# A change to a kernel

A Trainium2 kernel in raw Bass. Each change is traced through the code before it is run; then its result is given, and at the end why.

## The inputs

From the reference program:

~~~python
kernel_name = 'mk_decoder_postln_d1_seqx_r8_4dee4f'
~~~

The reference program's inputs, by name, type and shape:

~~~text
x: float32 [16, 56, 128]
ctx_768: float32 [16, 1500, 96]
L0_attn_in_proj_w: float32 [128, 288]
L0_attn_conv_w: float32 [4, 1, 288]
L0_attn_conv_b: float32 [288]
L0_attn_theta: float32 [1, 1, 32, 4, 4]
L0_attn_decay_slopes: float32 [28]
L0_attn_anchor_slopes: float32 [4]
L0_attn_score_scale: float32 [32]
L0_attn_deriv_logits: float32 [3]
L0_attn_norm_scale: float32 [32]
L0_attn_W_re: float32 [16, 4]
L0_attn_W_im: float32 [16, 4]
L0_attn_out_proj_w: float32 [128, 128]
L0_xattn_Wq: float32 [128, 128]
L0_xattn_bq: float32 [128]
L0_xattn_Wk: float32 [96, 128]
L0_xattn_bk: float32 [128]
L0_xattn_Wv: float32 [96, 128]
L0_xattn_bv: float32 [128]
L0_ffn_Wr: float32 [8, 128]
L0_ffn_br: float32 [8]
L0_ffn_W1: float32 [8, 512, 128]
L0_ffn_b1: float32 [8, 512]
L0_ffn_W2: float32 [8, 128, 512]
L0_ffn_b2: float32 [8, 128]
L0_ffn_gamma: float32 [128]
L0_ffn_beta: float32 [128]
~~~

## The kernel

This version passes the check below. Parts that the changes do not touch are left out, as marked.

~~~python
from contextlib import ExitStack
from math import log, pi, sqrt
import numpy as np
import concourse.bass as bass
from concourse import mybir
ALU = mybir.AluOpType
ACT = mybir.ActivationFunctionType
AX = mybir.AxisListType
F32 = mybir.dt.float32
F16 = mybir.dt.float16
I32 = mybir.dt.int32
U32 = mybir.dt.uint32
B, L, D = 16, 56, 128
# ... lines 14 to 16 left out
E, F = 8, 512
# ... lines 18 to 21 left out
PAIRS = B // 2
PT = 2 * L
PPH = PAIRS // HALVES
GAP = 64
GT = GAP + L
# ... lines 27 to 33 left out
XP = PAIRS - 1
TS = 128
REGION = -(-XP * PT // TS)
EXTRA = (2 * XP * PT - 2) // TS
TILES = E + EXTRA
ROWS = (E * REGION + 1) * TS
ROW = D + 2
# ... lines 41 to 43 left out
BIAS_ROWS = 40
GROUPS = (range(0, 2), range(2, 4), range(4, 5), range(5, 6), range(6, 7))
# ... lines 46 to 57 left out
SMALL = [("group_mask", D), ("ident", D), ("w_out", D), ("w_qT", D),
         ("b_q", 1), ("w_k", DC + 1), ("w_v", D), ("w_r", E), ("b_r", E), ("gamma", D), ("beta", D), ("iota", E),
         ("dest", 2 * XP), ("region", E), ("extra", EXTRA)]
HALF = [("before", PT), ("ident", 128), ("ones", TS), ("pick", E * TS)]
def places(names):
    at, n = {}, 0
    for name, width in names:
        at[name] = (n, n + width)
        n += width
    return at, n
class Own:
    def __init__(self, eng, sem):
        self.eng, self.sem, self.base, self.n = eng, sem, 0, 0
    def turn(self, base):
        self.base, self.n = base, 0
    def mark(self, ins):
        ins.then_inc(self.sem, 1)
        self.n += 1
        return self.base + self.n
    def need(self, value):
        self.eng.wait_ge(self.sem, value)
def decoder_kernel(nc, x_T, x_tok, ctx, ctx_T, first, conv_w, small, half, ones, bias, w_1, w_2, slots, ret, out):
    with ExitStack() as stack:
        def sb(name, shape, dt=F32):
            return stack.enter_context(nc.sbuf_tensor(name, shape, dt))
        def sem(name):
            return stack.enter_context(nc.semaphore(name))
        bank = stack.enter_context(nc.psum_tensor("bank", [128, 8, 512], F32))
# ... lines 86 to 90 left out
        def par(name, rows=128):
            a, b = at1[name] if name in at1 else at2[name]
            return (first_sb if name in at1 else small_sb)[0:rows, a:b]
        ident = par("ident")
# ... lines 95 to 107 left out
        x1 = sb("x1", [PT, PAIRS, D])
        rows_late = sb("rows_late", [128, 2 * PAIRS * D])
        x2 = rows_late[0:PT, 0:PAIRS * D].rearrange("p (i d) -> p i d", i=PAIRS)
        x2b = rows_late[0:PT, PAIRS * D:].rearrange("p (i d) -> p i d", i=PAIRS)
# ... lines 112 to 138 left out
        stat = sb("stat", [PT, PAIRS, 6])
        mv = sb("mv", [PT, PAIRS, 2])
        lnv = sb("lnv", [PT, PAIRS])
        rstd = sb("rstd", [PT, PAIRS])
# ... lines 143 to 156 left out
        before16, ident16, ones16 = (half_sb[:, at4[name][0]:at4[name][1]] for name in ("before", "ident", "ones"))
        before16 = before16[0:PT]
        pick = half_sb[:, at4["pick"][0]:at4["pick"][1]].rearrange("p (e t) -> p e t", e=E)
        rows = mix[0:PT].rearrange("p x c w -> p (x c w)")[:, 0:XP * 2 * ROW].rearrange("p (i w n) -> p i w n", i=XP, w=2)
# ... lines 161 to 168 left out
        slot_e = sb("slot_e", [PT, XP, E])
        slot_c = sb("slot_c", [PT, XP, 2, E])
        slot_i = sb("slot_i", [PT, XP, 2], I32)
# ... lines 172 to 183 left out
        got = ctxT_all[0:PT, TILES * ROW:TILES * ROW + 2 * XP * D].rearrange("p (i w d) -> p i w d", i=XP, w=2)
# ... lines 185 to 198 left out
        rank_at = [bank[0:PT, 7, 128 + 16 * n:128 + 16 * n + len(g) * E].rearrange("p (i e) -> p i e", e=E)
                   for n, g in enumerate(GROUPS)]
        total_at = bank[0:32, 3, 0:E]
        nmr = sb("nmr", [PT, PAIRS])
        rstd2 = sb("rstd2", [PT, PAIRS])
        acc = xtok
# ... lines 205 to 261 left out
        r_log, r_lg, r_top, r_idx = sem("logits_done"), sem("logits_read"), sem("top_two_found"), sem("top_two_indexed")
        r_sel, r_rank, r_rk = sem("choices_ready"), sem("ranks_done"), sem("ranks_read")
        r_diff, r_exp = sem("top_difference_ready"), sem("top_weights_ready")
        r_slot, r_wt = sem("slots_ready"), sem("route_weights_in_rows")
        r_dest, r_hi, r_row = sem("row_destinations_set"), sem("row_high_ready"), sem("rows_ready")
        r_scat = sem("rows_scattered")
        r_cnt, r_map = sem("expert_counts_done"), sem("tile_map_ready")
        r_chosen = sem("choices_compared")
        m_rw7 = sem("last_pair_weights_ready")
        t_x7h, t_x7 = sem("last_pair_high_ready"), sem("last_pair_split")
        t_ld = [sem(f"tile_loaded_{n}") for n in range(E)]
        t_T, t_xv, t_xa = sem("tile_turned"), sem("fixed_tile_turned_read"), sem("extra_tile_turned_read")
        t_stage = sem("extra_tile_weights_staged")
        t_h, t_hh, t_hl = sem("tile_hidden_done"), sem("tile_hidden_high"), sem("tile_hidden_low")
        t_o, t_os, t_acc = sem("tile_out_done"), sem("tile_out_weighted"), sem("last_pair_out_added")
        t_sc = [sem(f"tile_scattered_{n}") for n in range(OB)]
        g_ld = [sem(f"outs_returned_{q}") for q in range(4)]
        f_y = sem("sums_done")
# ... lines 280 to 286 stand in the diff
        Z_ORDER = [(0, VALUE), (0, SCORE), (1, VALUE), (1, SCORE), (0, GATE), (1, GATE)]
        Z = {cg: n for n, cg in enumerate(Z_ORDER)}
        Y_BANK, SS_BANK, O_BANK = (6, 7), (7, 6), (3, 7)
# ... lines 290 to 295 stand in the diff
            return sum(kind == "tile" for kind, _ in SEQUENCE[:n + 1])
        def at_tile(t):
            return SEQUENCE.index(("tile", t))
        THIRD_BANK = [6] + [3] * (PAIRS - 1)
        C_EPS, C_HALFPI, C_FACTOR, C_ONE, C_ROUTE = range(5)
        @block.sync
        def _(sp_):
            sp_.dma_start(first_sb[:], first).then_inc(s_in, 16)
            def taps(g):
                sp_.dma_start(convw_sb[:, g].rearrange("p k n -> p (k n)"),
                              conv_w[g * TAPS * D:(g + 1) * TAPS * D].partition_broadcast(128)).then_inc(s_cw[g], 16)
            taps(VALUE)
            def tokens(c):
                sp_.dma_start(xpad[:, c * HB:(c + 1) * HB], x_T[:, c * HB:(c + 1) * HB]).then_inc(s_xT[c], 16)
            tokens(0)
            taps(SCORE)
            tokens(1)
            taps(GATE)
            sp_.dma_start(small_sb[:], small).then_inc(s_par, 16)
            sp_.dma_start(xtok[:], x_tok).then_inc(s_xtok, 16)
            sp_.dma_start(ctxT_all[DC:DC + 1], ones).then_inc(s_ones, 16)
            def ctx_pair(i):
                s = i % SLOTS
                for j in range(2):
                    sp_.dma_start(ctxT_slot[0:DC, s, j, :], ctx_T[2 * i + j]).then_inc(s_ctxT[s], 16)
            def ctx_rows(i):
                s = i % SLOTS
                for j in range(2):
                    sp_.dma_start(ctx_slot[:, s, j],
                                  ctx[2 * i + j]).then_inc(s_ctx[s], 16)
            def load_w(which, e, s):
                src = (w_1, w_2)[which][e]
                sp_.dma_start(w_raw[:, s, which, :], src).then_inc(s_w[RAW * which + s], 16)
# ... lines 329 to 331 left out
            sp_.wait_ge(s_pat, 1)
            for n in range(E * REGION // PATTERN):
                sp_.dma_start(slots[n * PATTERN * TS:(n + 1) * PATTERN * TS].rearrange("(p r) w -> p (r w)", p=TS),
                              pattern.rearrange("p r w -> p (r w)")).then_inc(s_init, 16)
            sp_.dma_start(slots[E * REGION * TS:], pattern[:, 0, :]).then_inc(s_init, 16)
            sp_.dma_start(half_sb[:], half).then_inc(s_half, 16)
            sp_.wait_ge(s_z, 6)
            sp_.dma_start(bias_raw[0:BIAS_ROWS], bias).then_inc(s_bias, 16)
            sp_.wait_ge(a_s, 1)
            ctx_pair(SLOTS)
            sp_.wait_ge(s_init, 16 * (E * REGION // PATTERN + 1))
# ... lines 343 to 345 left out
            sp_.wait_ge(a_s, 2)
            ctx_pair(SLOTS + 1)
            for i in range(PAIRS - SLOTS):
                sp_.wait_ge(a_pv, i + 1)
                ctx_rows(i + SLOTS)
                if i + SLOTS + 2 < PAIRS:
                    sp_.wait_ge(a_s, i + 3)
                    ctx_pair(i + SLOTS + 2)
            for e in range(RAW, E):
                for which in range(2):
                    sp_.wait_ge(m_wl, 2 * (e - RAW) + which + 1)
                    load_w(which, e, e % RAW)
            sp_.wait_ge(r_scat, 16 * 2 * XP)
            for t in range(E):
                sp_.dma_start(xs[:, t, :], slots[t * REGION * TS:t * REGION * TS + TS]).then_inc(t_ld[t], 16)
            sp_.wait_ge(r_map, 1)
            for t in range(E, TILES):
                at = sp_.value_load(map_r[0:1, t - E:t - E + 1], min_val=0, max_val=E * REGION)
                sp_.wait_ge(t_ld[t % E], 16 * (t // E))
                sp_.dma_start(xs[:, t, :], slots[bass.ds(at * TS, TS)]).then_inc(t_ld[t % E], 16)
            for n in range(OB):
                sp_.wait_ge(t_sc[n], 16 * len(range(n, TILES, OB)))
# ... lines 368 to 378 stand in the diff
                for _ in range(n):
                    mm = pe.matmul(bank[:, to, 0:HW // 2], reset[:, 0:D], reset[:, 0:HW // 2], start=True,
                                   stop=True)
                return mm
            pe.wait_ge(s_warm, 1)
            keep_warm(7).then_inc(s_warm, 1)
            for c, g in Z_ORDER:
                if g == VALUE:
                    pe.wait_ge(s_xT[c], 16)
                pe.wait_ge(s_convw, (VALUE, SCORE, GATE).index(g) + 1)
                for k in range(TAPS):
                    mm = pe.matmul(bank[:, Z[c, g], 0:HW], w_conv[:, g, k, :],
                                   xpad[:, HB * c:HB * (c + 1), k:k + L], start=(k == 0), stop=(k == TAPS - 1))
                mm.then_inc(s_z, 1)
            def group_sums(c, n, ks=(0, 1)):
                pe.wait_ge(s_blk, 1)
                for k in ks:
                    pe.wait_ge(s_terms, 4 * c + 2 * n + k + 1)
# ... lines 397 to 401 left out
            def group_squares(c, first, last, done):
                pe.wait_ge(s_sq, done)
                for j in range(first, last):
                    mm = pe.matmul(bank[:, SS_BANK[c], 0:HW], par("group_mask"),
# ... lines 406 to 409 left out
            def project_out(c):
                pe.wait_ge(s_yg, c + 1)
                for j in range(PPH):
                    mm = pe.matmul(bank[0:PT, O_BANK[c], j * D:(j + 1) * D], y_gated[:, c, j * PT:(j + 1) * PT],
                                   par("w_out"), start=True, stop=True)
                mm.then_inc(s_o, 1)
            def turn_x1(n):
                pe.wait_ge(s_x1, n + 1)
                for j in X1_PARTS[n]:
                    k = j - X1_PARTS[n][0]
                    mm = pe.transpose(bank[:, T_BANK[n], k * PT:(k + 1) * PT], x1[:, j, :], ident[0:PT, 0:PT])
# ... lines 421 to 426 left out
            def scores(i):
# ... lines 428 to 430 left out
                for n in range(SB):
                    for j, rows in ((0, GAP), (1, L)):
                        at = i * PT + j * L
                        mm = pe.matmul(bank[j * GAP:j * GAP + rows, n, 0:SN], qk_all[:, at:at + rows],
                                       ctxT_slot[:, s, j, n * SN:(n + 1) * SN], start=True, stop=True)
                mm.then_inc(a_s, 1)
            def turn_weights(i, third):
                if third == 2 and THIRD_BANK[i] == 3:
                    pe.wait_ge(a_et, 2 * i + 1)
                to = (3, 4, THIRD_BANK[i])[third]
                for c in range(4 * third, 4 * third + 4):
                    mm = pe.transpose(bank[0:KP, to, (c % 4) * GT:(c % 4 + 1) * GT],
                                      exp_sb[i % 2][:, c * KP:(c + 1) * KP], ident[0:GT, 0:GT])
# ... lines 444 to 457 left out
            def turn_sum(i):
# ... lines 459 to 463 left out
                pe.transpose(bank[0:DC + 1, TURN_BANK, 256:256 + GT], u_sb[:], ident[0:GT, 0:GT]).then_inc(a_ut, 1)
            def values(i):
                pe.wait_ge(a_utsb, i + 1)
                pe.matmul(bank[0:PT, SUM_BANK, 128:128 + D], uT_sb[:], par("w_v", DC + 1), start=True,
                          stop=True).then_inc(a_r, 1)
            def turn_x2(i):
                pe.wait_ge(a_x2, i + 1)
                pe.wait_ge(a_utsb, i + 1)
                pe.transpose(bank[:, TURN_BANK, 384:384 + PT], x2[:, i, :], ident[0:PT, 0:PT]).then_inc(a_x2t, 1)
            def logits(i):
# ... lines 474 to 480 left out
                pe.matmul(logit_at[i], x2T[:, i % 2, :], par("w_r"), start=True, stop=True).then_inc(r_log, 1)
            def ranks(n):
                pairs = GROUPS[n]
                a, b = pairs[0], pairs[-1] + 1
                def before(j, start=False, stop=False):
                    to = max(a, j + 1)
                    return pe.matmul(rank_at[n][:, to - a:, :], ones16[0:PT, 0:PT],
                                     sel[:, j, :].unsqueeze(1).broadcast_to([PT, b - to, E]), start=start, stop=stop)
# ... lines 489 to 498 left out
            def totals():
                for j in range(XP):
                    mm = pe.matmul(total_at, ones16[0:PT, 0:32], sel[:, j, :], start=(j == 0), stop=(j == XP - 1))
# ... lines 502 to 563 left out
            pe.matmul(bank[:, 7, 0:DC + 1], par("w_qT"), par("w_k"), start=True, stop=True)
            pe.matmul(bank[0:DC + 1, 7, 128:129], par("w_k"), par("b_q"), start=True, stop=True).then_inc(a_wqk, 1)
# ... lines 566 to 614 left out
            def hidden(n):
# ... lines 616 to 628 left out
                for f in range(FC):
                    to = bank[:, n % 3, f * TS:f * TS + cols]
                    at = slice(f * 128, (f + 1) * 128)
                    pe.matmul(to, b1_hl[:, at], b[:, 0:cols], start=True, stop=False)
                    for m, (part, half) in enumerate(((0, 0), (0, 1), (1, 0))):
                        mm = pe.matmul(to, w[:, 0, part, at], x[:, half, 0:cols], start=False, stop=(m == 2))
                mm.then_inc(t_h, 1)
            def outs(n):
# ... lines 637 to 639 left out
                to = bank[0:cols, 4 + n % 3, 0:D]
                if n >= 3:
                    if pairs_done(n - 3):
                        pe.wait_ge(t_acc, pairs_done(n - 3))
                    if tiles_done(n - 3):
                        pe.wait_ge(t_os, tiles_done(n - 3))
                pe.matmul(to, b[:, 0:cols], b2_hl[:], start=True, stop=False)
                for h_, part, done in ((hh, 0, t_hh), (hh, 1, t_hh), (hl, 0, t_hl)):
                    pe.wait_ge(done, n + 1)
                    for f in range(FC):
                        mm = pe.matmul(to, h_[:, n % 3, f, 0:cols], w[:, 1, part, f * D:(f + 1) * D], start=False,
                                       stop=(h_ is hl and f == FC - 1))
                mm.then_inc(t_o, 1)
            pe.wait_ge(s_half, 16)
            pe.wait_ge(s_blo, 1)
            keep_warm(1, 0)
            hidden(0)
            for n in range(len(SEQUENCE)):
                if n == HEAD - 1:
                    turn_tile(0)
                    turn_tile(1)
                elif HEAD <= n < HEAD + TILES - 2:
                    turn_tile(n + 2 - HEAD)
# ... lines 663 to 678 stand in the diff
            act.preload_act_table_set("natural_log_exp_and_others")
            act.wait_ge(s_sd, 1)
            nc.scalar.activation(sp[:, 1:2], sp[:, 0:1], ACT.Exp, scale=-1.0).then_inc(s_sp, 1)
            nc.scalar.activation(dsm[:, 4:7], dsm[:, 0:3], ACT.Exp).then_inc(s_sp, 1)
            act.wait_ge(s_sp, 1)
            act.wait_ge(s_cst, 1)
            nc.scalar.activation(sp[:, 2:3], sp[:, 1:2], ACT.Ln, bias=cst[:, C_ONE:C_ONE + 1]).then_inc(s_sp, 1)
            act.wait_ge(s_sd, 2)
            nc.scalar.activation(time_w[:], par("dist"), ACT.Exp, scale=sp[:, 3:4]).then_inc(s_sp, 1)
            act.wait_ge(s_in, 16)
            def read_values(c):
                act.wait_ge(s_z, Z[c, VALUE] + 1)
                nc.scalar.activation(xv[:, c, :], bank[:, Z[c, VALUE], 0:HW], ACT.Identity,
                                     bias=par("conv_b")[:, 0:1]).then_inc(s_xv, 1)
            def read_scores(c):
                act.wait_ge(s_z, Z[c, SCORE] + 1)
                act.wait_ge(s_sd, 3)
                nc.scalar.activation(sc[:, c, :], bank[:, Z[c, SCORE], 0:HW], ACT.Identity, bias=sbias[:],
                                     scale=par("score_scale")).then_inc(s_sc, 1)
# ... lines 698 to 700 left out
            def read_gates(c):
                act.wait_ge(s_z, Z[c, GATE] + 1)
                nc.scalar.activation(gate[:, c, :], bank[:, Z[c, GATE], 0:HW], ACT.Silu,
                                     bias=par("conv_b")[:, 1:2]).then_inc(s_gate, 1)
            def angles(c):
                act.wait_ge(s_xv, c + 1)
                for k in range(2):
                    for m in (2 * k, 2 * k + 1):
                        ins = nc.scalar.activation(ph[c][:, m, :], xv[:, c, :], ACT.Identity, scale=theta_t[:, m:m + 1])
                    ins.then_inc(s_angle, 1)
            def cosines(c):
                for k in range(2):
                    m = slice(2 * k, 2 * k + 2)
# ... lines 714 to 716 left out
                    nc.scalar.activation(pc[c][:, m, :], pc[c][:, m, :], ACT.Sin, scale=-TURN,
                                         bias=cst[:, C_HALFPI:C_HALFPI + 1]).then_inc(s_cos, 1)
            def sines(c):
                for k in range(2):
                    m = slice(2 * k, 2 * k + 2)
                    nc.scalar.activation(ph[c][:, m, :], ph[c][:, m, :], ACT.Sin, scale=TURN).then_inc(s_sin, 1)
            def square(c, first, last):
# ... lines 724 to 727 left out
                w = slice(first * HW, last * HW)
                nc.scalar.activation(sums[:, w], sums[:, w], ACT.Square).then_inc(s_sq, 1)
            def factor(c):
                act.wait_ge(s_v, c + 1)
                a = own.mark(nc.scalar.activation(sc[:, c, :], sc[:, c, :], ACT.Ln, scale=2.0 ** -V_DOWN))
                own.need(a)
                nc.scalar.activation(sc[:, c, :], sc[:, c, :], ACT.Exp, scale=-0.5,
                                     bias=cst[:, C_FACTOR:C_FACTOR + 1]).then_inc(s_f, 1)
            def inv_std(own_, var, tmp, to, done):
                a = own_.mark(nc.scalar.activation(tmp, var, ACT.Ln, bias=cst[0:PT, C_EPS:C_EPS + 1]))
                own_.need(a)
                nc.scalar.activation(to, tmp, ACT.Exp, scale=-0.5).then_inc(done, 1)
            def mix_inv_std(n):
                w = slice(X1_PARTS[n][0], X1_PARTS[n][-1] + 1)
                act.wait_ge(s_var, n + 1)
                inv_std(own, mv[:, w, 1], lnv[:, w], rstd[:, w], s_rstd)
# ... lines 744 to 747 left out
            def folded_query_weights():
                act.wait_ge(a_wqk, 1)
                nc.scalar.copy(w_qk[:], bank[:, 7, 0:DC + 1]).then_inc(a_wqksb, 1)
                nc.scalar.activation(qkbias[:], bank[0:DC + 1, 7, 128:129], ACT.Copy, scale=1.0 / sqrt(D)
                                     ).then_inc(a_wqksb, 1)
            def queried_keys(n):
                act.wait_ge(a_qk, n + 1)
                a, b = X1_PARTS[n][0] * PT, (X1_PARTS[n][-1] + 1) * PT
                nc.scalar.activation(qk_all[:, a:b], bank[0:DC + 1, QK_BANK[n], 0:b - a], ACT.Identity,
                                     bias=qkbias[:], scale=1.0 / sqrt(D)).then_inc(a_qksb, 1)
            loop = Own(act, loop_a)
            def weights_exp(i):
                s = i % 2
                act.wait_ge(a_max, i + 1)
                nc.scalar.activation(exp_sb[s].rearrange("q (n k) -> q n k", n=SB), bank[0:GT, 0:SB, 0:SN], ACT.Exp,
                                     bias=neg_max[0:GT, :], accum_out=den[:, s:s + 1]).then_inc(a_exp, 1)
# ... lines 764 to 775 left out
            def route_weights(n):
                w = slice(GROUPS[n][0], GROUPS[n][-1] + 1)
# ... lines 778 to 780 left out
                a = own.mark(nc.scalar.activation(tsm[:, 2, w], tsm[:, 1, w], ACT.Ln, bias=cst[0:PT, C_ONE:C_ONE + 1]))
                own.need(a)
                act.wait_ge(r_dest, 1)
                nc.scalar.activation(rows[:, w, 0, D], tsm[:, 2, w], ACT.Exp, scale=-1.0,
                                     bias=cst[0:PT, C_ROUTE:C_ROUTE + 1]).then_inc(r_exp, 1)
            def bias_high():
                act.wait_ge(s_bias, 16)
                act.wait_ge(s_bz, 1)
                nc.scalar.activation(b1_hl[0:BIAS_ROWS], bias_raw[0:BIAS_ROWS, 0:F], ACT.Copy)
                nc.scalar.activation(b2_hl[0:BIAS_ROWS], bias_raw[0:BIAS_ROWS, F:], ACT.Copy, scale=WS
                                     ).then_inc(s_bhi, 1)
            def last_weights():
                act.wait_ge(r_diff, PAIRS - 2)
                a = own.mark(nc.scalar.activation(tsm[:, 1, XP:], tsm[:, 0, XP:], ACT.Exp))
                own.need(a)
                a = own.mark(nc.scalar.activation(tsm[:, 2, XP:], tsm[:, 1, XP:], ACT.Ln,
                                                  bias=cst[0:PT, C_ONE:C_ONE + 1]))
                own.need(a)
                nc.scalar.activation(tsm[:, 3, XP:], tsm[:, 2, XP:], ACT.Exp, scale=-1.0,
                                     bias=cst[0:PT, C_ROUTE:C_ROUTE + 1]).then_inc(r_exp, 1)
            def high_rows(i):
                act.wait_ge(r_dest, 1)
                act.wait_ge(a_x2, i + 1)
                nc.scalar.activation(rows16[:, i, :, 0:D], x2[:, i, :].unsqueeze(1).broadcast_to([PT, 2, D]),
                                     ACT.Copy).then_inc(r_hi, 1)
            def split_high(which, e):
# ... lines 807 to 810 left out
                if e < 6:
                    a = own.mark(nc.scalar.activation(raw, raw, ACT.Copy, scale=WS))
                    own.need(a)
                nc.scalar.activation(home16[:, e, which, 0, :], raw, ACT.Copy, scale=1.0 if e < 6 else WS
# ... lines 815 to 886 left out
            nc.scalar.copy(x7[:, 0, :], x2T[:, XP % 2, :]).then_inc(t_x7h, 1)
# ... lines 888 to 898 left out
            def turned_tile(t):
                act.wait_ge(t_T, t + 1)
                act.wait_ge(t_h, at_tile(t - 3) + 1)
                nc.scalar.copy(xT[:, t % 3].rearrange("p w t -> p (w t)"), turn16[t % 2][:, 0:2 * TS]).then_inc(t_xa, 1)
            def weighted(n):
                t = SEQUENCE[n][1]
                act.wait_ge(t_o, n + 1)
                if t >= OB:
                    act.wait_ge(t_sc[t % OB], 16 * (t // OB))
                nc.scalar.activation(out_st[:, t % OB, :], bank[:, 4 + n % 3, 0:D], ACT.Copy,
                                     scale=xs[:, t, D:D + 1]).then_inc(t_os, 1)
            hidden_high(0)
            for n in range(len(SEQUENCE)):
                if HEAD <= n + 2 < HEAD + TILES and SEQUENCE[n + 2][1] >= E:
                    turned_tile(SEQUENCE[n + 2][1])
                if n + 1 < len(SEQUENCE):
                    hidden_high(n + 1)
                if n in (0, 1):
                    split_high(0, 6 + n)
# ... lines 918 to 946 stand in the diff
            V = nc.vector
            V.memset(reset[:, 0:HW], 1.0).then_inc(s_warm, 1)
            own.mark(V.memset(reset[:, HW:], 1.0))
            V.memset(u_sb[:, DC:], 1.0)
            V.memset(cst[:, C_EPS:C_EPS + 1], LN_EPS)
            V.memset(cst[:, C_HALFPI:C_HALFPI + 1], pi / 2)
            V.memset(cst[:, C_FACTOR:C_FACTOR + 1], -0.5 * V_DOWN * log(2.0))
            V.memset(cst[:, C_ROUTE:C_ROUTE + 1], -2.0 * log(WS))
            V.memset(ones8[:], 1.0)
            V.memset(cst[:, C_ONE:C_ONE + 1], 1.0).then_inc(s_cst, 1)
            def fold(g):
                dve.wait_ge(s_cw[g], 16)
                V.tensor_tensor(w_conv[:, g], par("w_in")[:, g * D:(g + 1) * D].unsqueeze(1)
                                .broadcast_to([128, TAPS, D]), convw_sb[:, g], ALU.mult).then_inc(s_convw, 1)
            dve.wait_ge(s_in, 16)
            fold(VALUE)
            own.mark(V.scalar_tensor_tensor(sp[:, 0:1], par("slope"), -1.0, par("slope"), ALU.mult, ALU.max))
            a = own.mark(V.tensor_reduce(dsm[:, 3:4], par("deriv"), AX.X, ALU.max))
            own.need(a)
            V.tensor_scalar(dsm[:, 0:3], par("deriv"), dsm[:, 3:4], None, ALU.subtract).then_inc(s_sd, 1)
            own.mark(V.tensor_scalar(theta_t[:], par("theta"), 1.0 / (2 * pi), None, ALU.mult))
            dve.wait_ge(s_sp, 3)
            a = own.mark(V.scalar_tensor_tensor(sp[:, 3:4], par("slope"), 0.0, sp[:, 2:3], ALU.max, ALU.add))
            own.need(a)
            V.tensor_scalar(sp[:, 3:4], sp[:, 3:4], -1.0, None, ALU.mult).then_inc(s_sd, 1)
            V.tensor_tensor(sbias[:], par("conv_b")[:, 2:3], par("score_scale"), ALU.mult).then_inc(s_sd, 1)
            a = own.mark(V.tensor_reduce(dsm[:, 7:8], dsm[:, 4:7], AX.X, ALU.add))
# ... lines 974 to 984 left out
            W = M * HW
# ... lines 986 to 988 left out
            def polynomial(c):
                a = own.mark(V.tensor_scalar(poly[c], xv[:, c, :], dsm[:, 11:12], dsm[:, 9:10], ALU.mult, ALU.add))
                own.need(a)
                own.mark(V.tensor_tensor(poly[c], poly[c], xv[:, c, :], ALU.mult))
            def weights(c):
# ... lines 994 to 1000 left out
                V.scalar_tensor_tensor(poly[c], poly[c], dsm[:, 8:9], pw, ALU.add, ALU.mult).then_inc(s_poly, 1)
            def phases(c, k, between=None):
# ... lines 1003 to 1005 left out
                a = own.mark(V.tensor_scalar(whole, part_, MAGIC, -MAGIC, ALU.add, ALU.add))
# ... lines 1007 to 1009 left out
                V.tensor_tensor(part_, part_, whole, ALU.subtract).then_inc(s_phase, 1)
# ... lines 1011 to 1019 left out
            def sin_terms(c, k):
# ... lines 1021 to 1023 left out
                at = W + k * W2
                V.tensor_tensor(terms[:, at:at + W2].rearrange("p (m w) -> p m w", m=2),
                                ph[c][:, 2 * k:2 * k + 2, :],
                                poly[c].unsqueeze(1).broadcast_to([128, 2, HW]), ALU.mult).then_inc(s_terms, 1)
            def scan(at, k):
                w = slice(at + k * W2, at + (k + 1) * W2)
                return V.tensor_tensor_scan(sums[:, w], reset[:, 0:W2], terms[:, w], 0.0, ALU.mult, ALU.add)
# ... lines 1031 to 1035 left out
            def scan_weights():
                return own.mark(V.tensor_tensor_scan(sums[:, 2 * W:2 * W + HW], reset[:, 0:HW],
                                                     terms[:, 2 * W:2 * W + HW], 0.0, ALU.mult, ALU.add))
# ... lines 1039 to 1043 left out
            def scan_y(c):
                dve.wait_ge(s_y, 2 * c + 2)
                V.tensor_tensor_scan(y_gated[:, c, :], reset[:, 0:HW], bank[:, Y_BANK[c], 0:HW], 0.0, ALU.mult,
                                     ALU.add).then_inc(s_ys, 1)
# ... lines 1048 to 1053 left out
            def variance(c):
                dve.wait_ge(s_ss, c + 1)
                own.need(dens[c])
                V.scalar_tensor_tensor(sc[:, c, :], bank[:, SS_BANK[c], 0:HW], 1.0 / (2 * H * M), sc[:, c, :],
                                       ALU.mult, ALU.add).then_inc(s_v, 1)
# ... lines 1059 to 1065 left out
            def mixed(c):
                w = slice(c * PPH, (c + 1) * PPH)
                dve.wait_ge(s_o, c + 1)
                return own.mark(V.tensor_tensor(x1[:, w, :], bank[0:PT, O_BANK[c], 0:PPH * D]
                                                .rearrange("p (j d) -> p j d", j=PPH), xtok[:, w, :], ALU.add))
            def mixed_stats(n, summed):
                own.need(summed)
                for j in X1_PARTS[n]:
                    a = own.mark(V.bn_stats(stat[:, j, :], x1[:, j, :]))
                own.need(a)
                for j in X1_PARTS[n]:
                    ins = V.bn_aggr(mv[:, j, :], stat[:, j, :])
                ins.then_inc(s_var, 1)
            def mixed_norm(n):
                dve.wait_ge(s_rstd, n + 1)
                for j in X1_PARTS[n]:
                    ins = V.tensor_scalar(x1[:, j, :], x1[:, j, :], mv[:, j, 0:1], rstd[:, j:j + 1],
                                          ALU.subtract, ALU.mult)
                ins.then_inc(s_x1, 1)
            def group_weights():
                a = own.mark(V.tensor_tensor(w_rin[:], par("w_ri").rearrange("p (j h) -> p j h", j=2 * M),
                                             par("norm_scale").unsqueeze(2).broadcast_to([128, 2 * M, H]), ALU.mult))
                own.need(a)
                V.tensor_tensor(w_blk[:].rearrange("p j (k h) -> p j k h", k=K),
                                w_rin[:].unsqueeze(2).broadcast_to([128, 2 * M, K, H]),
                                par("group_of").unsqueeze(1).unsqueeze(3).broadcast_to([128, 2 * M, K, H]), ALU.mult
# ... lines 1092 to 1116 left out
            summed = mixed(0)
            mixed_stats(0, summed)
            cos_terms(1, 1)
            mixed_norm(0)
            mixed_stats(1, summed)
# ... lines 1122 to 1135 left out
            def logit_read(a, b):
                dve.wait_ge(r_log, b)
                V.tensor_tensor(logit[:, a:b, :], bank[0:PT, 7, a * E:b * E].rearrange("p (i e) -> p i e", e=E),
                                par("b_r", PT).unsqueeze(1).broadcast_to([PT, b - a, E]), ALU.add).then_inc(r_lg, b - a)
            def top_two(a, b):
                w = slice(a, b)
# ... lines 1142 to 1145 left out
                V.tensor_tensor(tsm[:, 0, w], top[:, w, 1], top[:, w, 0], ALU.subtract).then_inc(r_diff, 1)
                for i in range(a, b):
                    V.max_index(topi[:, i, :], top[:, i, :], logit[:, i, :]).then_inc(r_idx, 1)
            def choose(a, b):
                w = slice(a, b)
                dve.wait_ge(r_idx, b)
                V.tensor_tensor(chosen[:, w], par("iota", PT).unsqueeze(1).unsqueeze(1).broadcast_to([PT, b - a, 2, E]),
                                topi[:, w, 0:2].unsqueeze(3).broadcast_to([PT, b - a, 2, E]), ALU.is_equal
                                ).then_inc(r_chosen, 1)
            def select(n):
# ... lines 1156 to 1158 left out
                V.tensor_tensor(sel[:, a:b], chosen[:, a:b, 0], chosen[:, a:b, 1], ALU.add).then_inc(r_sel, 1)
            def place(n):
                pairs = GROUPS[n]
                a, b = pairs[0], pairs[-1] + 1
                w = slice(a, b)
                dve.wait_ge(r_rank, n + 1)
                V.tensor_tensor(slot_e[:, w], rank_at[n], par("region", PT).unsqueeze(1)
                                .broadcast_to([PT, b - a, E]), ALU.add).then_inc(r_rk, 1)
# ... lines 1167 to 1171 left out
            def tile_map():
                extras = par("extra", 1)
# ... lines 1174 to 1177 left out
                m = own.mark(V.tensor_scalar(counts[:, 0, :], total_at[0:1], -(TS / 2 + 0.5), 1.0 / TS, ALU.add,
                                             ALU.mult))
                own.need(m)
                m = own.mark(V.tensor_scalar(counts[:, 1, :], counts[:, 0, :], MAGIC, -MAGIC, ALU.add, ALU.add))
# ... lines 1182 to 1184 left out
                m = own.mark(V.tensor_tensor_scan(counts[:, 2, :], ones8[:], counts[:, 0, :], 0.0, ALU.mult, ALU.add))
# ... lines 1186 to 1188 left out
                own.mark(V.tensor_reduce(mapf[:, 0, :], ge[:], AX.X, ALU.add))
                m = own.mark(V.tensor_tensor(ge_n[:], ge[:], by_expert(0), ALU.mult))
                own.need(m)
                m = own.mark(V.tensor_reduce(mapf[:, 1, :], ge_n[:], AX.X, ALU.add))
                own.need(m)
                own.mark(V.tensor_scalar(map_e[:], mapf[:, 0, :], float(E - 1), None, ALU.min))
                m = own.mark(V.scalar_tensor_tensor(mapf[:, 2, :], extras, 1.0, mapf[:, 1, :], ALU.add, ALU.subtract))
                own.need(m)
                m = own.mark(V.scalar_tensor_tensor(mapf[:, 3, :], mapf[:, 0, :], float(REGION), mapf[:, 2, :],
                                                    ALU.mult, ALU.add))
# ... lines 1199 to 1215 left out
            def attended(i, between=None):
                dve.wait_ge(a_r, i + 1)
                V.tensor_tensor(res[:], bank[0:PT, SUM_BANK, 128:128 + D], x1[:, i, :], ALU.add).then_inc(a_vr, 1)
                dve.wait_ge(a_vr, i + 1)
                a = loop.mark(V.bn_stats(attend_stat[:], res[:]))
                loop.need(a)
                V.tensor_copy(carrier[:, 0:1], cst[:, 0:1])
                V.bn_aggr(attend_mv[:], attend_stat[:]).then_inc(a_res, 1)
# ... lines 1224 to 1226 left out
                V.tensor_scalar(x2[:, i, :], res[:], attend_mv[:, 0:1], attend_rstd[:], ALU.subtract,
# ... lines 1228 to 1252 left out
            def bias_low():
                low = slice(32, BIAS_ROWS)
                dve.wait_ge(s_bhi, 1)
                V.tensor_tensor(b1_hl[low], bias_raw[low, 0:F], b1_hl[low], ALU.subtract)
                V.scalar_tensor_tensor(b2_hl[low], bias_raw[low, F:], WS, b2_hl[low], ALU.mult, ALU.subtract
# ... lines 1258 to 1287 left out
            def last_turn():
# ... lines 1289 to 1306 left out
                V.tensor_tensor(x7[:, 1, :], x2T[:, XP % 2, :], x7[:, 0, :], ALU.subtract).then_inc(t_x7, 1)
# ... lines 1308 to 1314 left out
            def last_route():
                logit_read(XP, PAIRS)
                top_two(XP, PAIRS)
                choose(XP, PAIRS)
                dve.wait_ge(r_chosen, len(GROUPS) + 1)
                dve.wait_ge(r_exp, len(GROUPS) + 1)
                own.mark(V.tensor_scalar(rw7[:, 0, :], chosen[:, XP, 0], tsm[:, 3, XP:], None, ALU.mult))
                m = own.mark(V.tensor_scalar(rw7[:, 1, :], chosen[:, XP, 1], tsm[:, 3, XP:], tsm[:, 1, XP:], ALU.mult,
                                             ALU.mult))
                own.need(m)
                V.tensor_tensor(rw7[:, 2, :], rw7[:, 0, :], rw7[:, 1, :], ALU.add).then_inc(m_rw7, 1)
# ... lines 1326 to 1330 left out
            def hidden_low(n):
# ... lines 1332 to 1336 left out
                V.scalar_tensor_tensor(hl[:, n % 3, :, 0:cols], bank[:, n % 3, :].rearrange("p (f t) -> p f t", f=FC)
                                       [:, :, 0:cols], 0.0, hh[:, n % 3, :, 0:cols], ALU.max, ALU.subtract
# ... lines 1339 to 1346 left out
            def split_low(which, e):
                dve.wait_ge(m_wl, 2 * e + which)
                dve.wait_ge(m_wh, 2 * e + which + 1)
                V.scalar_tensor_tensor(home16[:, e, which, 1, :], w_raw[:, e % RAW, which, :], WS,
                                       home16[:, e, which, 0, :], ALU.mult, ALU.subtract).then_inc(m_wl, 1)
            def pair_out(n):
# ... lines 1353 to 1356 left out
                else:
                    dve.wait_ge(t_acc, e)
                V.scalar_tensor_tensor(acc[:, XP, :], bank[0:PT, 4 + n % 3, 0:D], rw7[:, 2, e:e + 1],
                                       acc[:, XP, :] if e else x2[:, XP, :], ALU.mult, ALU.add).then_inc(t_acc, 1)
# ... lines 1361 to 1364 left out
                if k == 0:
                    dve.wait_ge(r_map, 1)
                expert.append(dve.value_load(map_e[0:1, k:k + 1], min_val=0, max_val=E - 1))
            for n in range(len(SEQUENCE)):
                if n == HEAD - 1:
                    turned_tile(0)
                    turned_tile(1)
                elif HEAD <= n < HEAD + E - 2:
                    turned_tile(n + 2 - HEAD)
                if n + 1 < len(SEQUENCE):
                    hidden_low(n + 1)
                if SEQUENCE[n][0] == "pair":
                    pair_out(n)
                if 2 <= n < 6:
                    split_low(n % 2, 5 + n // 2)
                for k in range(2 * n, 2 * n + 2) if n < 2 else range(n + 2, n + 3) if n + 2 < EXTRA else ():
                    expert_of_extra(k)
                if n == HEAD + E - 3:
# ... lines 1383 to 1436 stand in the diff
            G.memset(pattern, 0.0).then_inc(s_pat0, 1)
            pool.wait_ge(s_pat0, 1)
            G.memset(pattern[:, :, D + 1:].bitcast(U32), NOWHERE).then_inc(s_pat, 1)
            G.memset(b1_hl[:], 0.0)
            G.memset(b2_hl[:], 0.0).then_inc(s_bz, 1)
            def low_rows(i):
                pool.wait_ge(r_hi, i + 1)
                G.tensor_tensor(rows16[:, i, :, D:2 * D], x2[:, i, :].unsqueeze(1).broadcast_to([PT, 2, D]),
                                rows16[:, i, :, 0:D], ALU.subtract).then_inc(r_row, 1)
            def plus_beta(i):
                pool.wait_ge(a_x2, i + 1)
                G.tensor_tensor(x2b[:, i, :], x2[:, i, :], par("beta", PT), ALU.add).then_inc(m_x2b, 1)
            def split_low(which, e):
                pool.wait_ge(m_wh, 2 * e + which + 1)
                G.tensor_tensor(home16[:, e, which, 1, :], w_raw[:, e % RAW, which, :], home16[:, e, which, 0, :],
                                ALU.subtract).then_inc(m_wl, 1)
            def second_weights(n):
                w = slice(GROUPS[n][0], GROUPS[n][-1] + 1)
# ... lines 1455 to 1465 left out
            G.tensor_tensor(sums[:, 0:2 * HW], sums[:, 0:2 * HW], sums[:, 2 * HW:4 * HW], ALU.add).then_inc(s_fold, 1)
            pool.wait_ge(s_o, 2)
            G.tensor_copy(rows_u[:, :, :, D + 1], par("dest", PT).rearrange("p (i w) -> p i w", i=XP)).then_inc(r_dest, 1)
# ... lines 1469 to 1514 left out
            for t in range(TILES):
                pool.wait_ge(t_os, t + 1)
                G.indirect_dma_start(ret[:], bass.IndirectOffsetOnAxis(ap=xs_u[:, t, D + 1:D + 2], axis=0),
                                     out_st[:, t % OB, :], None, bounds_check=2 * XP * PT - 1, oob_is_err=False
                                     ).then_inc(t_sc[t % OB], 16)
    return nc
def kernel(x, ctx_768, L0_attn_in_proj_w, L0_attn_conv_w, L0_attn_conv_b, L0_attn_theta, L0_attn_decay_slopes,
# ... lines 1522 to 1531 left out
    def pad(a):
        a = f32(a)
        return np.concatenate([a, np.zeros((128 - a.shape[0], a.shape[1]), a.dtype)])
# ... lines 1535 to 1542 left out
    small = {
# ... lines 1544 to 1554 left out
        "ident": np.eye(128, dtype=np.float32),
# ... lines 1556 to 1562 left out
        "gamma": rows(L0_ffn_gamma),
        "beta": rows(L0_ffn_beta),
        "iota": rows(np.arange(E, dtype=np.float32)),
        "dest": (np.arange(128)[:, None] * 2 * XP + np.arange(2 * XP)[None]).astype(np.float32),
# ... lines 1567 to 1569 left out
    half = {
        "before": np.triu(np.ones((128, PT)), 1),
        "ident": np.eye(128),
# ... lines 1573 to 1575 left out
    bias = np.zeros((BIAS_ROWS, F + D), np.float32)
    for at in (0, 32):
        bias[at:at + E] = np.concatenate([f32(L0_ffn_b1), f32(L0_ffn_b2)], axis=1)
    ctx = f32(ctx_768)
    arrays = {
# ... lines 1581 to 1589 left out
        "bias": bias,
# ... lines 1591 to 1595 left out
    args = [nc.dram_tensor(name, a.shape, mybir.dt.from_np(a.dtype), kind="ExternalInput").ap()
# ... lines 1597 to 1599 left out
    ret = nc.dram_tensor("ret", (2 * XP * PT, D), F32, kind="Internal").ap()
# ... lines 1601 to 1603 left out
~~~

## The check

Each version is built for the chip and then run in the instruction-level simulator with its race detector on. The run must end, and the outputs must be finite and agree with the reference within bounds. A version can fail by a data race, a semaphore race, a deadlock, NaN or inf, wrong values, a read of memory that it has not written, or a refusal by the build. The simulator fills memory that was never written with NaN and refuses most reads of bytes that still belong to an earlier tile.

## Change 1, to the kernel above

~~~diff
--- before.py
+++ after.py
@@ -280,7 +280,8 @@
         m_x2b = sem("x2_plus_beta_ready")
         f_var, f_rstd = sem("first_variance_ready"), sem("first_rstd_ready")
         f_var2, f_rstd2 = sem("last_variance_ready"), sem("last_rstd_ready")
-        f_bias, f_out = sem("final_bias_ready"), sem("final_ready")
+        f_bias, f_out, f_outv = sem("final_bias_ready"), sem("final_ready"), sem("vector_final_ready")
+        f_cent, f_scaled, f_sum = sem("first_centred"), sem("first_scaled"), sem("first_sum_done")
         s_store = sem("stored")
         block = stack.enter_context(nc.Block())
         VALUE, GATE, SCORE = range(3)
@@ -290,6 +291,7 @@
         X1_PARTS = (range(0, 1), range(1, PPH), range(PPH, PAIRS))
         T_BANK, QK_BANK = (4, 3, 7), (6, 5, 7)
         SUM_BANK, TURN_BANK = 5, 6
+        SUM_AT, NORM_AT = (3, 7, 0, 1), (2, 5, 6, 4)
         def pairs_done(n):
             return sum(kind == "pair" for kind, _ in SEQUENCE[:n + 1])
         def tiles_done(n):
@@ -368,11 +370,12 @@
             for q in range(4):
                 w = slice(2 * q, min(2 * q + 2, XP))
                 sp_.dma_start(got[:, w], ret.rearrange("(p i w) d -> p i w d", p=PT, i=XP)[:, w]).then_inc(g_ld[q], 16)
-            for q in range(4):
-                sp_.wait_ge(f_out, q + 1)
-                w = slice(2 * q, 2 * q + 2)
+            for n, w in enumerate((slice(XP, PAIRS), slice(0, 2), slice(2, 4), slice(4, 6), slice(6, XP))):
+                sp_.wait_ge(f_outv, n + 1)
+                if 1 <= n < 4:
+                    sp_.wait_ge(f_out, n)
                 sp_.dma_start(out[:, w, :], x1[:, w, :]).then_inc(s_store, 16)
-            sp_.wait_ge(s_store, 16 * 4)
+            sp_.wait_ge(s_store, 16 * 5)
         @block.tensor
         def _(pe):
             def keep_warm(n, to=O_BANK[0]):
@@ -663,16 +666,31 @@
                 if n + 1 < len(SEQUENCE):
                     hidden(n + 1)
                 outs(n)
-            SUM_AT = (3, 7, 0, 1)
-            def summed(q, rows_, width, start=False, stop=False):
-                return pe.matmul(bank[0:PT, SUM_AT[q], 0:width], ident[0:PT, 0:PT], rows_, start=start, stop=stop)
+            def added(to, rows_, start=False, stop=False):
+                width = rows_.shape[1] * D
+                return pe.matmul(bank[0:PT, to, 0:width], ident[0:PT, 0:PT], rows_, start=start, stop=stop)
+            def returns(q):
+                w = slice(2 * q, min(2 * q + 2, XP))
+                added(SUM_AT[q], x2[:, w, :], start=True)
+                pe.wait_ge(g_ld[q], 16)
+                added(SUM_AT[q], got[:, w, 0, :])
+                added(SUM_AT[q], got[:, w, 1, :], stop=True).then_inc(f_y, 1)
+            def with_x2(q):
+                w = slice(2 * q, min(2 * q + 2, XP))
+                added(NORM_AT[q], x2b[:, w, :], start=True)
+                pe.wait_ge(f_scaled, q + 1)
+                added(NORM_AT[q], acc[:, w, :], stop=True).then_inc(f_sum, 1)
             pe.wait_ge(t_hl, len(SEQUENCE))
-            for q in range(4):
-                w = slice(2 * q, min(2 * q + 2, XP))
-                summed(q, x2[:, w, :], (w.stop - w.start) * D, start=True)
-                pe.wait_ge(g_ld[q], 16)
-                summed(q, got[:, w, 0, :], (w.stop - w.start) * D)
-                summed(q, got[:, w, 1, :], (w.stop - w.start) * D, stop=True).then_inc(f_y, 1)
+            pe.wait_ge(t_acc, E)
+            pe.wait_ge(m_x2b, PAIRS)
+            returns(0)
+            returns(1)
+            returns(2)
+            with_x2(0)
+            returns(3)
+            with_x2(1)
+            with_x2(2)
+            with_x2(3)
         @block.scalar
         def _(act):
             own = Own(act, own_a)
@@ -918,29 +936,38 @@
                     split_high(1, 6 + n)
                 if SEQUENCE[n][0] == "tile":
                     weighted(n)
-            def final_inv_std(q, second):
-                w = slice(2 * q, 2 * q + 2)
-                act.wait_ge(f_var2 if second else f_var, q + 1)
+            def final_inv_std(n, second):
+                w = slice(XP, PAIRS) if n == 0 else slice(2 * n - 2, min(2 * n, XP))
+                act.wait_ge(f_var2 if second else f_var, n + 1)
                 inv_std(own, mv[:, w, 1], lnv[:, w], rstd2[:, w] if second else rstd[:, w],
                         f_rstd2 if second else f_rstd)
+            def scaled(q):
+                act.wait_ge(f_cent, q + 1)
+                for j in range(2 * q, min(2 * q + 2, XP)):
+                    ins = nc.scalar.activation(acc[:, j, :], acc[:, j, :], ACT.Copy, scale=rstd[:, j:j + 1])
+                ins.then_inc(f_scaled, 1)
             def final_norm(q):
                 act.wait_ge(f_bias, q + 1)
-                for j in (2 * q, 2 * q + 1):
-                    ins = nc.scalar.activation(x1[:, j, :], acc[:, j, :], ACT.Identity, bias=nmr[:, j:j + 1],
-                                               scale=rstd2[:, j:j + 1])
-                ins.then_inc(f_out, 1)
+                j = 2 * q + 1
+                nc.scalar.activation(x1[:, j, :], bank[0:PT, NORM_AT[q], D:2 * D], ACT.Identity, bias=nmr[:, j:j + 1],
+                                     scale=rstd2[:, j:j + 1]).then_inc(f_out, 1)
             final_inv_std(0, False)
+            final_inv_std(0, True)
             final_inv_std(1, False)
-            final_inv_std(0, True)
+            scaled(0)
             final_inv_std(2, False)
-            final_norm(0)
+            scaled(1)
             final_inv_std(1, True)
             final_inv_std(3, False)
+            scaled(2)
+            final_norm(0)
+            final_inv_std(2, True)
+            final_inv_std(4, False)
+            scaled(3)
             final_norm(1)
-            final_inv_std(2, True)
+            final_inv_std(3, True)
             final_norm(2)
-            final_inv_std(3, True)
-            final_norm(3)
+            final_inv_std(4, True)
         @block.vector
         def _(dve):
             own = Own(dve, own_v)
@@ -1383,54 +1410,65 @@
                     dve.wait_ge(m_wl, 2 * E)
                 if HEAD + E - 3 <= n < HEAD + TILES - 3:
                     staged(n - (HEAD + E - 3))
-            def summed_at(j):
-                if j == XP:
-                    return acc[:, j, :]
-                return bank[0:PT, (3, 7, 0, 1)[j // 2], (j % 2) * D:(j % 2 + 1) * D]
+            def moments(n, at, done):
+                pairs = range(XP, PAIRS) if n == 0 else range(2 * n - 2, min(2 * n, XP))
+                for j in pairs:
+                    a = own.mark(V.bn_stats(stat[:, j, :], at(j)))
+                own.need(a)
+                for j in pairs:
+                    a = V.bn_aggr(mv[:, j, :], stat[:, j, :])
+                a.then_inc(done, 1)
+            def returned_at(j):
+                return bank[0:PT, SUM_AT[j // 2], (j % 2) * D:(j % 2 + 1) * D]
+            def normed_at(j):
+                return bank[0:PT, NORM_AT[j // 2], (j % 2) * D:(j % 2 + 1) * D]
+            def last_pair():
+                j = XP
+                dve.wait_ge(t_acc, E)
+                dve.wait_ge(m_x2b, PAIRS)
+                moments(0, lambda j: acc[:, j, :], f_var)
+                dve.wait_ge(f_var, 1)
+                a = own.mark(V.scalar_tensor_tensor(acc[:, j, :], acc[:, j, :], mv[:, j, 0:1], par("gamma", PT),
+                                                    ALU.subtract, ALU.mult))
+                own.need(a)
+                dve.wait_ge(f_rstd, 1)
+                a = own.mark(V.scalar_tensor_tensor(acc[:, j, :], acc[:, j, :], rstd[:, j:j + 1], x2b[:, j, :],
+                                                    ALU.mult, ALU.add))
+                own.need(a)
+                moments(0, lambda j: acc[:, j, :], f_var2)
             def returned(q):
                 dve.wait_ge(f_y, q + 1)
-                if q == 3:
-                    dve.wait_ge(t_acc, E)
-                for j in (2 * q, 2 * q + 1):
-                    a = own.mark(V.bn_stats(stat[:, j, :], summed_at(j)))
-                own.need(a)
-                for j in (2 * q, 2 * q + 1):
-                    a = V.bn_aggr(mv[:, j, :], stat[:, j, :])
-                a.then_inc(f_var, 1)
-            def last_sum(q):
-                dve.wait_ge(m_x2b, PAIRS)
-                dve.wait_ge(f_var, q + 1)
-                for j in (2 * q, 2 * q + 1):
-                    a = own.mark(V.scalar_tensor_tensor(acc[:, j, :], summed_at(j), mv[:, j, 0:1], par("gamma", PT),
-                                                        ALU.subtract, ALU.mult))
-                own.need(a)
-                dve.wait_ge(f_rstd, q + 1)
-                for j in (2 * q, 2 * q + 1):
-                    a = own.mark(V.scalar_tensor_tensor(acc[:, j, :], acc[:, j, :], rstd[:, j:j + 1], x2b[:, j, :],
-                                                        ALU.mult, ALU.add))
-                own.need(a)
-                for j in (2 * q, 2 * q + 1):
-                    a = own.mark(V.bn_stats(stat[:, j, :], acc[:, j, :]))
-                own.need(a)
-                for j in (2 * q, 2 * q + 1):
-                    a = V.bn_aggr(mv[:, j, :], stat[:, j, :])
-                a.then_inc(f_var2, 1)
-            def final_bias(q):
-                w = slice(2 * q, 2 * q + 2)
-                dve.wait_ge(f_rstd2, q + 1)
-                V.scalar_tensor_tensor(nmr[:, w], mv[:, w, 0], -1.0, rstd2[:, w], ALU.mult, ALU.mult).then_inc(f_bias, 1)
+                moments(q + 1, returned_at, f_var)
+                dve.wait_ge(f_var, q + 2)
+                for j in range(2 * q, min(2 * q + 2, XP)):
+                    ins = V.scalar_tensor_tensor(acc[:, j, :], returned_at(j), mv[:, j, 0:1], par("gamma", PT),
+                                                 ALU.subtract, ALU.mult)
+                ins.then_inc(f_cent, 1)
+            def summed(q):
+                dve.wait_ge(f_sum, q + 1)
+                moments(q + 1, normed_at, f_var2)
+            def vector_final(n):
+                j = XP if n == 0 else 2 * n - 2
+                dve.wait_ge(f_rstd2, n + 1)
+                if 0 < n < 4:
+                    V.scalar_tensor_tensor(nmr[:, j + 1:j + 2], mv[:, j + 1:j + 2, 0], -1.0, rstd2[:, j + 1:j + 2],
+                                           ALU.mult, ALU.mult).then_inc(f_bias, 1)
+                V.tensor_scalar(x1[:, j, :], normed_at(j) if n else acc[:, j, :], mv[:, j, 0:1], rstd2[:, j:j + 1],
+                                ALU.subtract, ALU.mult).then_inc(f_outv, 1)
+            last_pair()
             returned(0)
+            vector_final(0)
             returned(1)
-            last_sum(0)
+            summed(0)
             returned(2)
-            final_bias(0)
-            last_sum(1)
+            vector_final(1)
+            summed(1)
             returned(3)
-            final_bias(1)
-            last_sum(2)
-            last_sum(3)
-            final_bias(2)
-            final_bias(3)
+            vector_final(2)
+            summed(2)
+            vector_final(3)
+            summed(3)
+            vector_final(4)
         @block.gpsimd
         def _(pool):
             G = nc.gpsimd
~~~

### Trace

1. Diff inventory.
- Semaphores: `f_outv`, `f_cent`, `f_scaled`, `f_sum` are added.
- Constants: `SUM_AT = (3, 7, 0, 1)` moves to shared scope and `NORM_AT = (2, 5, 6, 4)` is new.
- Sync: five stores of `x1` instead of four, gated by `f_outv` and `f_out`; `s_store` ends at 80.
- Tensor: `returns(q)` fills SUM_AT banks; `with_x2(q)` sums `x2b` and `acc` in NORM_AT banks; waits on `t_acc` and `m_x2b` are added.
- Scalar: `final_inv_std` has five groups; `scaled(q)` multiplies `acc` by `rstd` in place; `final_norm(q)` handles one odd pair from PSUM.
- Vector: `moments`, `last_pair`, `returned`, `summed` and `vector_final` replace the old tail. They touch `stat`, `mv`, `acc`, `nmr`, `x1`, and the SUM_AT and NORM_AT banks.

2. Stores. Slices are 7:8, 0:2, 2:4, 4:6, 6:7. `vector_final(n)` writes pair 7 for n=0, then 0, 2, 4, 6. `final_norm(q)` writes 1, 3, 5 for q=0..2. The store of 0:2 waits for `f_outv` 2 and `f_out` 1; that of 4:6 waits for 4 and 3; 6:7 waits for `f_outv` 5 alone, since pair 6 is even. Five stores make 80. All counts match.

3. Are the NORM_AT banks free when the tensor engine writes them? Bank 2 held hidden results, read up to `t_hl`, and `pe.wait_ge(t_hl, len(SEQUENCE))` covers it. Banks 4, 5 and 6 held `outs`, read by `pair_out` and `weighted`. `t_acc` counts only pairs. For tiles, `returns(0)` precedes `with_x2(0)` and waits `g_ld[0]`. That load is issued after every `t_sc` wait, and each scatter followed `pool.wait_ge(t_os, t + 1)`. So all weighted reads are finished.

4. Accumulation groups. `with_x2(0)` opens bank 2 with `start=True` on `x2b[:, 0:2]`, 256 fp32 columns, then adds `acc[:, 0:2]` with `stop=True`. The returns groups use other banks, so no start clears another's bits. For q=3 the width is 128. Operands are SBUF fp32, 112 partitions, and each output lies in one bank. `x2b` is finished by `pe.wait_ge(m_x2b, PAIRS)`.

5. Can the waits form a cycle? The vector order is last_pair, returned0, final0, returned1, summed0, returned2, final1, summed1, returned3, final2, summed2, final3, summed3, final4. `last_pair` needs `f_rstd` 1 and supplies `f_var2` 1, answered by the scalar's second call. `summed(0)` needs `f_sum` 1, hence `f_scaled` 1, hence `f_cent` 1 from returned0. Middle trip: `vector_final(2)` needs `f_rstd2` 3, from `final_inv_std(2, True)`, which needs `f_var2` 3 from summed(1); the scalar's preceding `final_norm(0)` needs `f_bias` 1 from final1, already issued. Last trip: final4 needs `f_rstd2` 5, after `f_var2` 5 from summed3. `final_norm(2)` needs `f_bias` 3 from final3. No cycle appears.

6. Is the overwrite of `mv` and `stat` ordered? `summed(0)` rewrites `mv` pairs 0:2 after `f_sum` 1. That implies `f_scaled` 1, issued on the scalar after the Ln that read `mv`, whose completion `own.need(a)` waited for. For pair 7, `f_rstd` 1 precedes the second moments. The vector's own reads of `mv` follow waits on `f_var` or `f_rstd2`. These accesses are ordered.

7. Does `scaled(0)` see a finished `rstd`? The preceding call is `final_inv_std(1, False)`, with w = 0:2. Its Exp writes `rstd[:, 0:2]` and increments `f_rstd` to 2. Next comes `act.wait_ge(f_cent, 1)`, then `activation(acc[:, 0, :], ..., scale=rstd[:, 0:1])`. No scalar wait names `f_rstd`. Could `f_cent` carry it? The vector reaches `f_cent` 1 after `dve.wait_ge(f_y, 1)`, its moments, `dve.wait_ge(f_var, 2)` and the centring. Its only earlier `f_rstd` wait is for 1, for pair 7. So `f_cent` 1 can arrive before the Exp finishes, and nothing orders the write of `rstd[:, 0:2]` with its read.

8. Does the scalar queue's own order close it? In-order issue is not completion. The Trainium skill's Vector engine page reports the measured stale read without a semaphore, for a per-partition operand from the preceding op, and names a ScalarE accumulator output used as the next `scale` as the same case. `inv_std` itself puts `own.need(a)` between Ln and Exp for this kind of dependency. The old `final_norm` read `rstd2` only after `f_bias`, which followed the vector's wait on `f_rstd2`. The new `scaled` has no such link. The same gap opens at `scaled(1)` after `final_inv_std(2, False)`. This is a race on every schedule.

9. The `acc` handoff. The vector writes `acc[:, 0:2]`; the last write increments `f_cent`, and earlier ones on the same queue finish before it in a strict FIFO. The scalar rewrites in place, then `f_scaled` frees the tensor read. This part is sound.

10. Can the vector and scalar engines read one PSUM bank together? In `vector_final(1)`, the `nmr` instruction increments `f_bias` to 1, and the following `V.tensor_scalar` reads `normed_at(0)`, bank 2 columns 0:128. `final_norm(0)` waits for `f_bias` 1 and reads bank 2 columns 128:256, same partitions. The scalar never waits for `f_outv`. The waits before it (`f_var2` 2, `f_var` 4, `f_cent` 3) are all met by instructions before `vector_final(1)`. The Trainium skill's PSUM page counts read against read on one bank and quadrant as a collision. Banks 5 and 6 repeat this for n=2 and 3. It is a second unordered pair.

11. Weighing. Counts, bank reuse, accumulation and progress hold. Two gaps remain: `rstd` written and read on the scalar engine with no semaphore, met first at `scaled(0)`, and the shared NORM_AT bank reads. Both belong to the data race class. The `rstd` one is met first and needs no particular timing to be unordered. The forecast is that the race detector stops this version there.

Verdict before the run: it fails with a data race (chance of passing: 6 in 100).

### Result

The version failed with a data race.

~~~text
RaceCondition: Single-core race (core 0)
READ(rstd) without proper synchronization with prior op WRITE(rstd) which is Activation instruction #216, but this READ is only synchronized with Activation instructions through #215.
Prior Instruction I-2740 : ACT Activation wait:S[scalar_own]>=36 out=[dt.float32@rstd_set:[[8, 112], [1, 2]]] in=[dt.float32@lnv_set:[[8, 112], [1, 2]], 0, -0.5, 0] func=ActivationFunctionType.Exp  update:S[first_rstd_ready]++1
[cut]
~~~

## Trying a fix

Step 7 found it: activation #216, whose `first_rstd_ready` is `f_rstd`, writes two `rstd` columns, while `scaled` is synchronized only through #215. A scalar wait for `f_rstd` at `q + 2` is owed. Step 10's shared-bank reads are ordered too, with `f_outv`.

~~~diff
--- before.py
+++ after.py
@@ -944,4 +944,5 @@
             def scaled(q):
                 act.wait_ge(f_cent, q + 1)
+                act.wait_ge(f_rstd, q + 2)
                 for j in range(2 * q, min(2 * q + 2, XP)):
                     ins = nc.scalar.activation(acc[:, j, :], acc[:, j, :], ACT.Copy, scale=rstd[:, j:j + 1])
@@ -949,4 +950,5 @@
             def final_norm(q):
                 act.wait_ge(f_bias, q + 1)
+                act.wait_ge(f_outv, q + 2)
                 j = 2 * q + 1
                 nc.scalar.activation(x1[:, j, :], bank[0:PT, NORM_AT[q], D:2 * D], ACT.Identity, bias=nmr[:, j:j + 1],
~~~

The Exp for pair group `q + 1` raises `f_rstd` to `q + 2` before `scaled(q)` in scalar order, so that wait is met. `f_outv` reaches `q + 2` in `vector_final(q + 1)`, whose `f_rstd2` comes before `final_norm(q)`, and the vector work ahead of it needs only earlier scaling. No cycle follows. The remaining risk is a race in the new tail that the first message hid, such as one on reused banks; counts and handoffs favour a pass. Chance of passing: 88 in 100.

The patched version passed the check.

The run confirms that the patched version, which was not run on a chip, passes with both waits together. The `f_rstd` wait cures the reported race by naming the producer's increment. The `f_outv` wait was not tested alone: the detector never reported the shared-bank reads, so its need rests on the printed lines. It gives up the overlap of the two final reads of one bank. The five stores and both engines' shares of the work remain.

## Why change 1 failed

The rule that decides the case is in the message: on the scalar engine, a read of another instruction's output on the same engine needs a wait or an explicit drain that covers that instruction, and queue order is no substitute. Before the change, the vector engine applied `rstd` itself in `last_sum`, after `dve.wait_ge(f_rstd, q + 1)`. Moving the scaling to the engine that wrote `rstd` left that wait behind.

The Vector engine page that step 8 cites measured stale reads on trn2 for a ScalarE accumulator output used as the next op's `scale`. This version was not run on a chip, but nothing orders its Exp's write before that read, so a stale scale is possible there too.

The trace in hindsight. The forecast was right, by the real cause. Step 7 decided it, by showing that `f_cent` 1 needs no more than `f_rstd` 1, and step 8 ruled out queue order as a cover. The result settles that the checker demands a semaphore here even on one engine.

Step 10's second fault was not reported, and no run tested it alone. By the printed lines it was real: `f_bias` was raised before `V.tensor_scalar` read the same bank. The patched version makes `final_norm(q)` wait for that instruction's own increment of `f_outv`.

To carry over. When an operation moves to the engine that computed one of its operands, such as a per-partition `scale`, check that a wait covers the instruction that wrote the operand. That may be a wait for its own increment, or a handshake from another engine that had itself waited until that instruction was done.
